# A change to a kernel

A Trainium2 kernel in raw Bass. Each change is traced through the code before it is run; then its result is given, and at the end why.

## The inputs

From the reference program:

~~~python
kernel_name = 'mk_decoder_postln_d1_seqx_r8_61fc00'
~~~

The reference program's inputs, by name, type and shape:

~~~text
x: float32 [4, 256, 256]
ctx_1024: float32 [4, 256, 128]
L0_attn_weight_qkv: float32 [3072, 256]
L0_attn_weight_proj: float32 [256, 2048]
L0_xattn_in_proj_w: float32 [256, 128]
L0_xattn_conv_w: float32 [256, 1, 4]
L0_xattn_conv_b: float32 [256]
L0_xattn_x_proj_w: float32 [40, 256]
L0_xattn_dt_proj_w: float32 [256, 8]
L0_xattn_dt_proj_b: float32 [256]
L0_xattn_A_log: float32 [256, 16]
L0_xattn_D: float32 [256]
L0_ffn_W_up: float32 [256, 256]
L0_ffn_W_down: float32 [256, 256]
L0_ffn_W_gate: float32 [8, 256]
L0_ffn_W_expert: float32 [256, 256]
~~~

## The kernel

This version passes the check below. Parts that the changes do not touch are left out, as marked.

~~~python
from contextlib import ExitStack
import concourse.bass as bass
from concourse import mybir
ALU = mybir.AluOpType
ACT = mybir.ActivationFunctionType
AX = mybir.AxisListType
F32 = mybir.dt.float32
F16 = mybir.dt.float16
BF16 = mybir.dt.bfloat16
I32 = mybir.dt.int32
P = 128
B, S, HID = 4, 256, 256
NH, NKV, D = 16, 4, 128
QPG = NH // NKV
GW = (QPG + 2) * D
NG = B * NKV
T = B * S
KT = HID // P
DM, NS, DC, DTR = 128, 16, 4, 8
DT = 256 // P
NE = 8
# ... lines 22 to 27 stand in the diff
Y_OUT = 1.0 / 256.0
MASKED = -3.0e38
SMALL = 0.01
def batch_group(i):
    return (i // NKV, i % NKV) if isinstance(i, int) else ((i >> 2) & 3, i & 3)
def decoder_kernel(nc, xT, x, wqkvT, wpT, ctxT, inT, conv_w, conv_b, xprojT, dtT, dt_b, A_log, D_skip,
                   upT, downT, gateT, expert, out):
    bc_rows = nc.dram_tensor("bc_rows", (2 * NS, T), F32, kind="Internal").ap()
    with ExitStack() as ctx:
        def sb(name, shape, dt=F32):
            return ctx.enter_context(nc.sbuf_tensor(name, shape, dt))
        def sem(name):
            return ctx.enter_context(nc.semaphore(name))
        xT_f = sb("xT_f", [P, KT, T])
        xT_hi = sb("xT_hi", [P, KT, T], F16)
# ... lines 43 to 49 left out
        resid = sb("resid", [P, B * KT, HID])
# ... lines 51 to 62 left out
        ident = sb("ident", [P, P])
# ... lines 64 to 68 left out
        cb = sb("cb", [P, DT])
        xp_w = sb("xp_w", [P, DT, DTR + 2 * NS])
        dt_w = sb("dt_w", [DTR, 2 * P])
        dtb = sb("dtb", [P, DT])
        a_mat = sb("a_mat", [P, DT, NS])
        d_col = sb("d_col", [P, DT])
        u = sb("u", [P, DT, T])
        dt = sb("dt", [P, DT, T])
        du = sb("du", [P, DT, T])
        y_acc = sb("y_acc", [P, DT, T])
        decay = sb("decay", [P, DT, T])
        drive = sb("drive", [P, DT, T])
        h_st = sb("h_st", [P, DT, B * (S + DC - 1)])
        b_row = sb("b_row", [P, T])
        c_row = sb("c_row", [P, 2, T])
# ... lines 84 to 96 stand in the diff
        top_s = sb("top_s", [P, 2 * B, 1])
        top_r = sb("top_r", [P, 2 * B, 1])
        rw = sb("rw", [P, 2 * B, 2])
        rw_sum = sb("rw_sum", [P, 2 * B, 1])
        ctx_sb = du[:, 0, :]
        x_pad = h_st[:].rearrange("p j (b l) -> p j b l", b=B)
        wq_flat = wqkv_f[:].rearrange("p k n -> p (k n)")
        z_silu = wq_flat[:, 0:2048].rearrange("p (t n) -> p t n", n=HID)
        gated = wq_flat[:, 2048:4096].rearrange("p (t n) -> p t n", n=HID)
        x2T = wq_flat[:, 4096:6144].rearrange("p (k t) -> p k t", k=KT)
        wp_flat = wp_f[:].rearrange("p h n -> p (h n)")
# ... lines 108 to 114 stand in the diff
        ps_pt = [bank[5], bank[6]]
        x_loaded, x_rest_loaded = sem("x_loaded"), sem("x_rest_loaded")
        wq0_loaded, wq1_loaded, wq_loaded = sem("wq0_loaded"), sem("wq1_loaded"), sem("wq_loaded")
        wp0_loaded, wp_loaded = sem("wp0_loaded"), sem("wp_loaded")
        ctx_loaded, cw_loaded, scanw_loaded, late_loaded = sem("ctx_loaded"), sem("cw_loaded"), sem("scanw_loaded"), sem("late_loaded")
        bc_stored, b_loaded, c_loaded, out_stored = sem("bc_stored"), sem("b_loaded"), sem("c_loaded"), sem("out_stored")
        pad_zeroed, consts, consts_b = sem("pad_zeroed"), sem("consts"), sem("consts_b")
        x_hi_done, x_lo_done, x_rest_lo = sem("x_hi_done"), sem("x_lo_done"), sem("x_rest_lo")
        wq_hi_done, wq_lo_done = sem("wq_hi_done"), sem("wq_lo_done")
        wp_hi_done, wp_lo_done = sem("wp_hi_done"), sem("wp_lo_done")
        in_done, pad_done, conv0_done, conv1_done, u_done = (sem("in_done"), sem("pad_done"), sem("conv0_done"),
                                                             sem("conv1_done"), sem("u_done"))
        xp_done, xdbl_done, dtp_done, dt_out = sem("xp_done"), sem("xdbl_done"), sem("dtp_done"), sem("dt_out")
        sp_exp, sp_ln, series0, a_exp, a_done = sem("sp_exp"), sem("sp_ln"), sem("series0"), sem("a_exp"), sem("a_done")
        series1, dt_log, dt_ready, du_done = sem("series1"), sem("dt_log"), sem("dt_ready"), sem("du_done")
        qk_ready, v_ready, qk_hi, qkv_out = sem("qk_ready"), sem("v_ready"), sem("qk_hi"), sem("qkv_out")
        scores_ready, max_done, exp_done = sem("scores_ready"), sem("max_done"), sem("exp_done")
        rsum_ready, probs_ready = sem("rsum_ready"), sem("probs_ready")
# ... lines 133 to 145 stand in the diff
            return bank[3 + unit if isinstance(i, int) and i == 0 else 3]
        block = ctx.enter_context(nc.Block())
        def loop(engine, start, end):
            return nc.Fori(start, end, engines=[engine], hint_back_edge=True)
        @block.sync
        def _(sp):
            xT_v = xT.rearrange("(k p) t -> p k t", p=P)
            wq_v = wqkvT.rearrange("(k p) n -> p k n", p=P)
            wp_v = wpT.rearrange("(h p) n -> p h n", p=P)
            sp.dma_start(ctx_sb, ctxT).then_inc(ctx_loaded, 16)
            sp.dma_start(in_w[:], inT).then_inc(ctx_loaded, 16)
            sp.dma_start(xT_f[:, :, 0:S], xT_v[:, :, 0:S]).then_inc(x_loaded, 16)
            sp.dma_start(wqkv_f[:, :, 0:GW], wq_v[:, :, 0:GW]).then_inc(wq0_loaded, 16)
            sp.dma_start(cw[:], conv_w.rearrange("(j p) k -> p j k", p=P)).then_inc(cw_loaded, 16)
            sp.dma_start(wqkv_f[:, :, GW:2 * GW], wq_v[:, :, GW:2 * GW]).then_inc(wq1_loaded, 16)
            sp.dma_start(wp_f[:, 0:QPG, :], wp_v[:, 0:QPG, :]).then_inc(wp0_loaded, 16)
            with nc.allow_non_contiguous_dma(reason="three short columns"):
                sp.dma_start(cb[:], conv_b.rearrange("(j p) -> p j", p=P)).then_inc(scanw_loaded, 16)
                sp.dma_start(dtb[:], dt_b.rearrange("(j p) -> p j", p=P)).then_inc(scanw_loaded, 16)
                sp.dma_start(d_col[:], D_skip.rearrange("(j p) -> p j", p=P)).then_inc(scanw_loaded, 16)
            sp.dma_start(xp_w[:], xprojT.rearrange("(j p) n -> p j n", p=P)).then_inc(scanw_loaded, 16)
            sp.dma_start(dt_w[:], dtT).then_inc(scanw_loaded, 16)
            sp.dma_start(a_mat[:], A_log.rearrange("(j p) n -> p j n", p=P)).then_inc(scanw_loaded, 16)
            sp.dma_start(wqkv_f[:, :, 2 * GW:], wq_v[:, :, 2 * GW:]).then_inc(wq_loaded, 16)
            sp.dma_start(wp_f[:, QPG:, :], wp_v[:, QPG:, :]).then_inc(wp_loaded, 16)
            sp.dma_start(xT_f[:, :, S:], xT_v[:, :, S:]).then_inc(x_rest_loaded, 16)
# ... lines 172 to 179 stand in the diff
            sp.dma_start(b_row[:], bc_rows[0:1, :].broadcast_to((P, T))).then_inc(b_loaded, 16)
            sp.dma_start(c_row[:, 0, :], bc_rows[NS:NS + 1, :].broadcast_to((P, T))).then_inc(c_loaded, 16)
            sp.wait_ge(c_loaded, 16)
            sp.dma_start(c_row[:, 1, :], bc_rows[NS + 1:NS + 2, :].broadcast_to((P, T))).then_inc(c_loaded, 16)
            with sp.Fori(1, NS - 2, 2) as n:
                for m in range(2):
                    sp.wait_ge(drive_ready, 2 * n + 2 * m)
                    sp.dma_start(b_row[:], bc_rows[bass.ds(n + m, 1), :].broadcast_to((P, T))).then_inc(b_loaded, 16)
                    sp.wait_ge(c_loaded, 16 * n + 16 * (m + 1))
                    sp.wait_ge(hc_ready, 2 * n + 2 * m)
                    sp.dma_start(c_row[:, m, :], bc_rows[bass.ds(n + (NS + 1 + m), 1), :].broadcast_to((P, T))
                                 ).then_inc(c_loaded, 16)
            sp.wait_ge(drive_ready, 2 * NS - 2)
            sp.dma_start(b_row[:], bc_rows[NS - 1:NS, :].broadcast_to((P, T))).then_inc(b_loaded, 16)
            out_v = out.rearrange("b (a p) n -> b p a n", p=P)
            for b in range(B):
                sp.wait_ge(y_ready, 2 * b + 2)
                sp.dma_start(out_v[b], res3[:, 2 * b:2 * b + 2, :]).then_inc(out_stored, 16)
            sp.wait_ge(out_stored, 16 * B)
        @block.tensor
        def _(pe):
            def products(o, lhs, rhs, start=True, stop=True, skip=False):
                n = len(lhs)
                for k in range(n):
                    (lh, ll), (rh, rl) = lhs[k], rhs[k]
# ... lines 205 to 208 left out
            def wq(g, off):
                return [(wqkv_hi[:, k, bass.ds(g * GW + off, D)], wqkv_lo[:, k, bass.ds(g * GW + off, D)]) for k in range(KT)]
            def xt(at, n):
                return [(xT_hi[:, k, bass.ds(at, n)], xT_lo[:, k, bass.ds(at, n)]) for k in range(KT)]
# ... lines 213 to 217 left out
            def k_unit(i):
                b, g = batch_group(i)
                products(ps_qkv(i, 2)[:, 0:S], wq(g, QPG * D), xt(b * S, S)).then_inc(qk_ready, 1)
# ... lines 221 to 296 left out
            def step(i, last=False, at=lambda place: None):
                transposes(i, 0)
                pe.wait_ge(qkv_out, 4 * i + 4)
                transposes(i, 1)
                at("q01")
                if not last:
                    q_unit(i + 1, 0)
                pv(i, 0)
                pv(i, 1)
                at("pv1")
                transposes(i, 2)
                transposes(i, 3)
                if not last:
                    pe.wait_ge(qkv_out, 4 * i + 5)
                    at("q23")
                    q_unit(i + 1, 1)
                at("pr01")
                project(i, 0)
                at("k")
                if not last:
                    pe.wait_ge(qkv_out, 4 * i + 6)
                    k_unit(i + 1)
                pv(i, 2)
                pv(i, 3)
                at("pv3")
                if not last:
                    pe.wait_ge(qkv_out, 4 * i + 7)
                    pe.wait_ge(exp_done, 4 * i + 4)
                    scores(i + 1)
                    at("v")
                    v_unit(i + 1)
                at("pr23")
                project(i, 1)
                at("end")
            def in_step0(place):
                if place == "q01":
                    pe.wait_ge(wq_lo_done, 2)
                elif place == "pr01":
                    pe.wait_ge(wp_lo_done, 1)
                elif place == "v":
                    pe.wait_ge(pt_out, QPG)
# ... lines 338 to 341 left out
                elif place == "end":
                    pe.wait_ge(xdbl_done, 2)
            def in_step1(place):
                if place == "q01":
                    pe.wait_ge(wq_lo_done, 3)
                elif place == "pr01":
                    pe.wait_ge(wp_lo_done, 2)
                elif place == "k":
# ... lines 350 to 410 stand in the diff
                act.wait_ge(in_done, 2 * j + c + 1)
                act.activation(x_pad[:, j, 2 * c:2 * c + 2, DC - 1:],
                               bank[4 + 2 * j + c][:].rearrange("p (b l) -> p b l", b=2), ACT.Copy).then_inc(pad_done, 1)
            def wq_high(g):
                w = slice(g * GW, (g + 1) * GW)
                act.activation(wqkv_hi[:, :, w], wqkv_f[:, :, w], ACT.Copy, scale=W_SCALE).then_inc(wq_hi_done, 1)
            act.wait_ge(x_loaded, 16)
            act.activation(xT_hi[:, :, 0:S], xT_f[:, :, 0:S], ACT.Copy).then_inc(x_hi_done, 1)
# ... lines 419 to 426 left out
            def qk_high(i, unit):
                act.wait_ge(qk_ready, 3 * i + unit + 1)
                o, n = ((q_hi[:, 0:512], 512), (q_hi[:, 512:1024], 512), (k_hi[:], 256))[unit]
                act.activation(o, ps_qkv(i, unit)[:, 0:n], ACT.Copy, scale=QK_OUT).then_inc(qk_hi, 1)
# ... lines 431 to 450 left out
            def scan_decay(n, j):
                act.wait_ge(scan_done, 2 * n + j + 1)
                act.activation(decay[:, j, :].rearrange("p (b l) -> p b l", b=B)[:, :, 1:],
                               dt[:, j, :].rearrange("p (b l) -> p b l", b=B)[:, :, 1:], ACT.Exp,
                               scale=a_mat[:, j, bass.ds(n, 1)]).then_inc(decay_ready, 1)
# ... lines 456 to 461 left out
            def step(i, slot, last=False):
                pt_copy(i, 0)
                pt_copy(i, 1)
                if not last:
                    qk_high(i + 1, 0)
                o_high(i, 0)
                pt_copy(i, 2)
                pt_copy(i, 3)
                if not last:
                    slot("q23")
                    qk_high(i + 1, 1)
                slot("k")
                if not last:
                    qk_high(i + 1, 2)
                slot("o")
                o_high(i, 1)
                if not last:
                    for h in range(QPG):
                        exps(i + 1, h)
                slot("end")
            def in_step0(slot):
                if slot == "k":
# ... lines 484 to 486 left out
                    act.activation(a_mat[:], a_mat[:], ACT.Exp).then_inc(a_exp, 1)
                if slot == "o":
                    act.wait_ge(conv0_done, DC)
                    act.activation(u[:, 0, :], decay[:, 0, :], ACT.Silu, bias=cb[:, 0:1]).then_inc(u_done, 1)
                    act.wait_ge(conv1_done, 2 * DC - 1)
                    act.activation(u[:, 1, :], decay[:, 1, :], ACT.Silu, bias=cb[:, 1:2]).then_inc(u_done, 1)
                if slot == "end":
                    for c in range(2):
                        act.wait_ge(xp_done, c + 1)
                        act.activation(xdbl[:, c * 512:(c + 1) * 512], bank[5 + c][0:DTR + 2 * NS, :],
                                       ACT.Copy).then_inc(xdbl_done, 1)
            def dt_copy(j, c):
                act.wait_ge(dtp_done, 2 * j + c + 1)
                w = slice(c * 512, (c + 1) * 512)
                act.activation(decay[:, j, w], bank[5 + c][:], ACT.Abs, bias=dtb[:, j:j + 1])
                act.activation(du[:, j, w], bank[5 + c][:], ACT.Relu, bias=dtb[:, j:j + 1]).then_inc(dt_out, 1)
            def soft_exp(j):
                act.wait_ge(dt_out, 2 * j + 2)
                act.activation(decay[:, j, :], decay[:, j, :], ACT.Exp, scale=-1.0).then_inc(sp_exp, 1)
            def soft_log(j):
                act.wait_ge(sp_exp, j + 1)
                act.activation(dt[:, j, :], decay[:, j, :], ACT.Ln, bias=1.0).then_inc(sp_ln, 1)
            def in_step1(slot):
                if slot == "k":
# ... lines 511 to 521 stand in the diff
                    soft_log(1)
                    act.preload_act_table(ACT.Exp)
            def in_step3(slot):
                if slot == "k":
                    act.wait_ge(a_done, 1)
                    act.wait_ge(dt_ready, 1)
                if slot == "o":
                    act.wait_ge(dt_ready, 2)
                scan_slots(0)(slot)
            def scan_slots(n):
                return lambda slot: scan_decay(n, "ko".index(slot)) if slot in "ko" else None
            step(0, in_step0)
            step(1, in_step1)
            step(2, in_step2)
            step(LAG, in_step3)
# ... lines 537 to 559 stand in the diff
            dve.tensor_tensor(xT_lo[:, :, 0:S], xT_f[:, :, 0:S], xT_hi[:, :, 0:S], ALU.subtract).then_inc(x_lo_done, 1)
            def wq_low(g):
                dve.wait_ge(wq_hi_done, g + 1)
                w = slice(g * GW, (g + 1) * GW)
                dve.scalar_tensor_tensor(out=wqkv_lo[:, :, w], in0=wqkv_f[:, :, w], scalar=W_SCALE, in1=wqkv_hi[:, :, w],
                                         op0=ALU.mult, op1=ALU.subtract).then_inc(wq_lo_done, 1)
            def wp_low(g):
                dve.wait_ge(wp_hi_done, g + 1)
                w = slice(g * QPG, (g + 1) * QPG)
                dve.scalar_tensor_tensor(out=wp_lo[:, w, :], in0=wp_f[:, w, :], scalar=W_SCALE, in1=wp_hi[:, w, :],
                                         op0=ALU.mult, op1=ALU.subtract).then_inc(wp_lo_done, 1)
            def conv_tap(k):
                acc = decay[:, 0, :].rearrange("p (b l) -> p b l", b=B)
                if k == 0:
# ... lines 574 to 576 left out
                    dve.tensor_scalar(acc, x_pad[:, 0, :, 0:S], cw[:, 0, 0:1], None, ALU.mult).then_inc(conv0_done, 1)
                else:
                    dve.wait_ge(conv0_done, k)
                    dve.scalar_tensor_tensor(out=acc, in0=x_pad[:, 0, :, k:k + S], scalar=cw[:, 0, k:k + 1], in1=acc,
                                             op0=ALU.mult, op1=ALU.add).then_inc(conv0_done, 1)
# ... lines 582 to 596 left out
            def normalise_probs(i, h):
                dve.wait_ge(exp_done, 4 * i + h + 1)
# ... lines 599 to 601 left out
                dve.tensor_scalar(e_sb[:, h, P:], e_sb[:, h, P:], rsum[:, h, 1:2], None, ALU.mult).then_inc(probs_ready, 1)
            def add_projection(i):
                dve.wait_ge(proj_done, 2 * i + 2)
                if not (isinstance(i, int) and i == 0):
                    dve.wait_ge(proj_added, i)
                r = resid[:, bass.ds(batch_group(i)[0] * 2, 2), :].rearrange("p a n -> p (a n)")
                dve.scalar_tensor_tensor(out=r, in0=ps_proj[:], scalar=Y_OUT, in1=r, op0=ALU.mult,
                                         op1=ALU.add).then_inc(proj_added, 1)
            def o_low(i, pair):
                dve.wait_ge(o_hi_done, 2 * i + pair + 1)
                dve.tensor_tensor(o_lo[:, 2 * pair:2 * pair + 2, :].rearrange("p h s -> p (h s)"), ps_o[:],
                                  o_hi[:, 2 * pair:2 * pair + 2, :].rearrange("p h s -> p (h s)"),
                                  ALU.subtract).then_inc(o_lo_done, 1)
            def scan(n, j):
# ... lines 616 to 622 stand in the diff
                dve.wait_ge(scan_done, 2 * n + j + 3)
                dve.wait_ge(c_loaded, 16 * n + 16)
                dve.tensor_tensor(h_st[:, j, 0:T], h_st[:, j, 0:T], c_row[:, bass.ds(n & 1, 1), :].rearrange("p a t -> p (a t)"),
                                  ALU.mult).then_inc(hc_ready, 1)
            conv_tap(0)
            wq_low(0)
# ... lines 629 to 637 left out
            def step(i, slot, last=False):
                normalise_probs(i, 2)
                normalise_probs(i, 3)
                slot(0)
                if not last:
                    qkv_low(i + 1, 0)
                if not (isinstance(i, int) and i == 0):
                    add_projection(i - 1)
                o_low(i, 0)
                slot(1)
                if not last:
                    qkv_low(i + 1, 1)
                slot(2)
                if not last:
                    qkv_low(i + 1, 2)
                slot(3)
                o_low(i, 1)
                if not last:
                    row_max(i + 1)
                    normalise_probs(i + 1, 0)
                    v_copy(i + 1)
                    normalise_probs(i + 1, 1)
# ... lines 660 to 690 left out
            def in_step1(slot):
                if slot == 0:
                    dve.wait_ge(late_loaded, 16 * 5)
# ... lines 694 to 698 left out
            def in_step2(slot):
                if slot == 0:
                    series_of_tile0()
                if slot == 3:
                    softplus(0)
            def in_step3(slot):
                if slot == 1:
                    softplus(1)
                scan_slots(0)(slot)
            def scan_slots(n):
                def slot(s):
                    if s >= 2 or not (isinstance(n, int) and n == 0):
                        (scan, times_c)[s % 2](*((n - 1, 1) if s < 2 else (n, 0)))
                return slot
            step(0, in_step0)
            step(1, in_step1)
            step(2, in_step2)
# ... lines 716 to 764 stand in the diff
                dve.wait_ge(route_exp, b + 1)
                dve.tensor_tensor(top_s[:, two, :], top_e[:, two, 0:1], top_e[:, two, 1:2], ALU.add).then_inc(route, 1)
                dve.wait_ge(route, n + 4)
                dve.reciprocal(top_r[:, two, :], top_s[:, two, :]).then_inc(route, 1)
                dve.wait_ge(route, n + 5)
                dve.tensor_tensor(rw[:, two, :], top_e[:, two, :], top_r[:, two, :].broadcast_to((P, 2, 2)),
# ... lines 771 to 788 stand in the diff
            pool.memset(mask_f[:], 0.0).then_inc(consts, 1)
            pool.memset(mhalf[:], -0.5)
            pool.memset(ident[:], 0.0).then_inc(consts, 1)
            pool.wait_ge(consts, 2)
            pool.affine_select(out=ident[:], in_=ident[:], compare_op=ALU.not_equal, fill=1.0, base=0, pattern=[[-1, P]],
# ... lines 794 to 797 left out
            pool.tensor_copy(ident_b[:], ident[:]).then_inc(consts_b, 1)
            pool.tensor_copy(mask_b[:], mask_f[:]).then_inc(consts_b, 1)
            def wq_high(g):
                w = slice(g * GW, (g + 1) * GW)
                pool.tensor_scalar(wqkv_hi[:, :, w], wqkv_f[:, :, w], W_SCALE, 1.0, ALU.mult, ALU.mult).then_inc(wq_hi_done, 1)
            def wp_high(g):
                w = slice(g * QPG, (g + 1) * QPG)
                pool.tensor_scalar(wp_hi[:, w, :], wp_f[:, w, :], W_SCALE, 1.0, ALU.mult, ALU.mult).then_inc(wp_hi_done, 1)
# ... lines 806 to 833 left out
            for j in range(DT):
                pool.wait_ge(u_done, j + 1)
                pool.tensor_scalar(y_acc[:, j, :], u[:, j, :], d_col[:, j:j + 1], 1.0, ALU.mult, ALU.mult).then_inc(acc_done, 1)
            def dt_u(j):
                pool.wait_ge(dt_ready, j + 1)
                pool.tensor_tensor(du[:, j, :], dt[:, j, :], u[:, j, :], ALU.mult).then_inc(du_done, 1)
            def drive_in(n, j):
                pool.wait_ge(b_loaded, 16 * n + 16)
                pool.wait_ge(scan_done, 2 * n + j + 1)
                pool.tensor_tensor(drive[:, j, :], du[:, j, :], b_row[:], ALU.mult).then_inc(drive_ready, 1)
            def accumulate(n, j):
                pool.wait_ge(hc_ready, 2 * n + j + 1)
                pool.wait_ge(acc_done, 2 * n + j + 1)
                pool.tensor_tensor(y_acc[:, j, :], y_acc[:, j, :], h_st[:, j, 0:T], ALU.add).then_inc(acc_done, 1)
            e, r = decay[:, 1, :], drive[:, 1, :]
            pool.wait_ge(sp_exp, 2)
            pool.tensor_scalar(r, e, 1.0 / 3.0, -0.5, ALU.mult, ALU.add).then_inc(series1, 1)
            pool.wait_ge(series1, 1)
            pool.tensor_tensor(r, r, e, ALU.mult).then_inc(series1, 1)
            pool.wait_ge(series1, 2)
            pool.tensor_scalar(r, r, 1.0, 1.0, ALU.mult, ALU.add).then_inc(series1, 1)
            pool.wait_ge(series1, 3)
            pool.tensor_tensor(r, r, e, ALU.mult).then_inc(series1, 1)
            for j in range(DT):
# ... lines 858 to 877 stand in the diff
    import numpy as np
    import concourse.bacc as bacc
    from concourse.bass_utils import run_bass_kernel_spmd
    x2 = np.asarray(x).reshape(B * S, HID)
    layout = {
        "xT": x2.T, "x": x2, "wqkvT": np.asarray(L0_attn_weight_qkv).T, "wpT": np.asarray(L0_attn_weight_proj).T,
        "ctxT": np.asarray(ctx_1024).reshape(B * S, DM).T, "inT": np.asarray(L0_xattn_in_proj_w).T,
# ... lines 885 to 887 left out
        "gateT": np.asarray(L0_ffn_W_gate).T, "expert": L0_ffn_W_expert,
# ... lines 889 to 899 left out
~~~

## The check

Each version is built for the chip and then run in the instruction-level simulator with its race detector on. The run must end, and the outputs must be finite and agree with the reference within bounds. A version can fail by a data race, a semaphore race, a deadlock, NaN or inf, wrong values, a read of memory that it has not written, or a refusal by the build. The simulator fills memory that was never written with NaN and refuses most reads of bytes that still belong to an earlier tile. The race detector takes semaphore waits and drains, with what follows from them, as order. Queue order serves between TensorE's matmuls and transposes, except in the row-tile case below; on another engine it does not order a compute instruction's write after an earlier compute instruction's read, whatever the distance. It also counts as data races, when nothing orders them, two engines on one PSUM bank and 32-partition quadrant, reads included; two matmuls from different row tiles of one tiling mode into one bank and quadrant; and two Pool instructions in which different Q7 cores both read or both write the same 16 partitions, the cores being counted from each operand's start partition. A wait on an engine's compute instruction covers its earlier compute instructions. Most reads of SBUF or PSUM bytes last written under another tensor's name are refused, padding included.

## Change 1, to the kernel above

~~~diff
--- before.py
+++ after.py
@@ -22,6 +22,8 @@
 EPS = 1e-5
 PE, ACTE, DVE, POOL = (mybir.EngineType.PE, mybir.EngineType.Activation, mybir.EngineType.DVE, mybir.EngineType.Pool)
 LAG = 3
+PE_TILE = DT * (NG - 1 - LAG) - 1
+TILES = DT * NS
 W_SCALE = 64.0
 QK_OUT = float(D) ** -0.25 / W_SCALE
 V_OUT = 1.0 / 16.0
@@ -84,13 +86,13 @@
         xdbl = sb("xdbl", [DTR + 2 * NS, T])
         up_w = sb("up_w", [P, KT, HID])
         down_w = sb("down_w", [P, KT, HID])
-        gate_w = sb("gate_w", [P, KT, NE])
-        exp_w = sb("exp_w", [P, KT, HID])
+        exp_w = sb("exp_w", [P, KT, HID + NE])
         stats = sb("stats", [P, 2 * B, 6])
         mv = sb("mv", [P, 2 * B, 2])
+        rstd = sb("rstd", [P, 2 * B])
         veps = sb("veps", [P, 2 * B])
-        rstd = sb("rstd", [P, 2 * B])
         mhalf = sb("mhalf", [P, 2 * B])
+        shift = sb("shift", [P, 2 * B])
         top = sb("top", [P, 2 * B, 8])
         top_d = sb("top_d", [P, 2 * B, 2])
         top_e = sb("top_e", [P, 2 * B, 2])
@@ -108,7 +110,9 @@
         hidden = wp_flat[:, 0:2048].rearrange("p (k t) -> p k t", k=KT)
         res3 = wp_flat[:, 2048:4096].rearrange("p (t n) -> p t n", n=HID)
         res2 = y_acc[:].rearrange("p j (t n) -> p (j t) n", n=HID)
-        bank = [ctx.enter_context(nc.psum_tensor(f"bank{n}", [P, 512], F32)) for n in range(8)]
+        y_ps = ctx.enter_context(nc.psum_tensor("y_ps", [P, 4, 512], F32))
+        bank = [y_ps[:, n, :] for n in range(4)]
+        bank += [ctx.enter_context(nc.psum_tensor(f"bank{n}", [P, 512], F32))[:] for n in range(4, 8)]
         ps_s0 = bank[0][:].rearrange("p (h t) -> p h t", h=QPG)
         ps_s1 = [bank[1 + n][:].rearrange("p (h t) -> p h t", h=2) for n in range(2)]
         ps_proj, ps_o = bank[4], bank[7]
@@ -133,13 +137,14 @@
         pt_ready, pt_out = sem("pt_ready"), sem("pt_out")
         pv_done, o_hi_done, o_lo_done = sem("pv_done"), sem("o_hi_done"), sem("o_lo_done")
         proj_done, proj_added = sem("proj_done"), sem("proj_added")
-        decay_ready, drive_ready, scan_done, hc_ready, acc_done = (sem("decay_ready"), sem("drive_ready"), sem("scan_done"),
-                                                                   sem("hc_ready"), sem("acc_done"))
-        st_done, mv_done, veps_done, rstd_done = sem("st_done"), sem("mv_done"), sem("veps_done"), sem("rstd_done")
+        decay_ready, drive_ready, scan_done, hc_ready, acc_done, ysum_done = (
+            sem("decay_ready"), sem("drive_ready"), sem("scan_done"), sem("hc_ready"), sem("acc_done"), sem("ysum_done"))
+        st_done, mv_done, veps_done = sem("st_done"), sem("mv_done"), sem("veps_done")
+        rstd_done, shift_done = sem("rstd_done"), sem("shift_done")
         x1_ready, z_ready, gated_ready, gT_ready, res2_ready = (sem("x1_ready"), sem("z_ready"), sem("gated_ready"),
                                                                 sem("gT_ready"), sem("res2_ready"))
         x2_ready, x2T_ps, x2T_ready = sem("x2_ready"), sem("x2T_ps"), sem("x2T_ready")
-        up_done, relu_done, gates_done, moe_done = sem("up_done"), sem("relu_done"), sem("gates_done"), sem("moe_done")
+        up_done, relu_done, expert_done, down_done = sem("up_done"), sem("relu_done"), sem("expert_done"), sem("down_done")
         route, route_exp, mix_done, res3_ready, y_ready = (sem("route"), sem("route_exp"), sem("mix_done"),
                                                            sem("res3_ready"), sem("y_ready"))
         def ps_qkv(i, unit):
@@ -172,8 +177,8 @@
             sp.dma_start(resid[:], x.rearrange("(t p) n -> p t n", p=P)).then_inc(late_loaded, 16)
             sp.dma_start(up_w[:], upT.rearrange("(k p) n -> p k n", p=P)).then_inc(late_loaded, 16)
             sp.dma_start(down_w[:], downT.rearrange("(k p) n -> p k n", p=P)).then_inc(late_loaded, 16)
-            sp.dma_start(gate_w[:], gateT.rearrange("(k p) n -> p k n", p=P)).then_inc(late_loaded, 16)
-            sp.dma_start(exp_w[:], expert.rearrange("(k p) n -> p k n", p=P)).then_inc(late_loaded, 16)
+            sp.dma_start(exp_w[:, :, HID:], gateT.rearrange("(k p) n -> p k n", p=P)).then_inc(late_loaded, 16)
+            sp.dma_start(exp_w[:, :, 0:HID], expert.rearrange("(k p) n -> p k n", p=P)).then_inc(late_loaded, 16)
             sp.wait_ge(xdbl_done, 2)
             sp.dma_start(bc_rows, xdbl[DTR:, :]).then_inc(bc_stored, 16)
             sp.wait_ge(bc_stored, 16)
@@ -350,61 +355,95 @@
                     pe.wait_ge(pt_out, 2 * QPG)
                     dt_proj(0, 0)
                     dt_proj(0, 1)
-                elif place == "v":
-                    pe.wait_ge(dt_out, 1)
+                elif place == "end":
+                    pe.wait_ge(dt_out, 2)
+                    pe.wait_ge(wq_lo_done, NKV)
+                    pe.wait_ge(wp_lo_done, NKV)
+                    pe.wait_ge(x_rest_lo, 2)
+            def in_step2(place):
+                if place == "k":
+                    pe.wait_ge(pt_out, 3 * QPG)
                     dt_proj(1, 0)
-                    pe.wait_ge(dt_out, 2)
                     dt_proj(1, 1)
                 elif place == "end":
                     pe.wait_ge(dt_out, 4)
-                    pe.wait_ge(wq_lo_done, NKV)
-                    pe.wait_ge(wp_lo_done, NKV)
-                    pe.wait_ge(x_rest_lo, 2)
+            def in_last_step(place):
+                if place == "k":
+                    add_tile(PE_TILE)
+                elif place == "pr23":
+                    add_tile(PE_TILE + 1)
             step(0, at=in_step0)
             step(1, at=in_step1)
-            with loop(PE, 2, NG - 1) as i:
+            step(2, at=in_step2)
+            with loop(PE, 3, NG - 1) as i:
                 step(i)
-            step(NG - 1, last=True)
+            def add_tile(m):
+                j = m % DT
+                if m < PE_TILE + DT:
+                    pe.wait_ge(exp_done, 4 * NG)
+                    pe.wait_ge(qkv_out, 4 * NG)
+                pe.wait_ge(hc_ready, m + 1)
+                for c in range(2):
+                    a = pe.matmul(y_ps[:, 2 * j + c, :], ident[:], h_st[:, j, c * 512:(c + 1) * 512],
+                                  start=m < PE_TILE + DT, stop=m >= TILES - DT)
+                a.then_inc(ysum_done, 1)
+            step(NG - 1, last=True, at=in_last_step)
+            pe.wait_ge(acc_done, DT + PE_TILE)
+            for j in range(DT):
+                for c in range(2):
+                    pe.matmul(y_ps[:, 2 * j + c, :], ident[:], y_acc[:, j, c * 512:(c + 1) * 512], start=False, stop=False)
+            for m in range(PE_TILE + 2, TILES):
+                add_tile(m)
             pe.wait_ge(late_loaded, 16 * 5)
+            pe.wait_ge(proj_added, NG)
             for b in range(B):
                 pe.wait_ge(gated_ready, b + 1)
                 for a in range(2):
                     for j in range(2):
-                        m = pe.transpose(bank[b][:, a * HID + j * P:a * HID + (j + 1) * P],
+                        m = pe.transpose(bank[4 + b][:, a * HID + j * P:a * HID + (j + 1) * P],
                                          gated[:, 2 * b + j, a * P:(a + 1) * P], ident[:])
                 m.then_inc(gT_ready, 1)
-            pe.wait_ge(proj_added, NG)
-            for b in range(B):
+            def x2_transposes(b):
                 pe.wait_ge(x2_ready, 2 * b + 2)
                 for k in range(KT):
                     for a in range(2):
-                        m = pe.transpose(bank[4 + b][:, k * S + a * P:k * S + (a + 1) * P],
+                        m = pe.transpose(bank[b][:, k * S + a * P:k * S + (a + 1) * P],
                                          res2[:, 2 * b + a, k * P:(k + 1) * P], ident[:])
                 m.then_inc(x2T_ps, 1)
-            for b in range(B):
+            def up(b):
                 pe.wait_ge(x2T_ready, b + 1)
                 for o in range(2):
                     for k in range(KT):
-                        m = pe.matmul(bank[b][:, o * S:(o + 1) * S], up_w[:, k, o * P:(o + 1) * P],
+                        m = pe.matmul(bank[4 + b][:, o * S:(o + 1) * S], up_w[:, k, o * P:(o + 1) * P],
                                       x2T[:, k, b * S:(b + 1) * S], start=k == 0, stop=k == KT - 1)
                 m.then_inc(up_done, 1)
-                for t in range(2 * b, 2 * b + 2):
+            def expert_and_down(b):
+                for t in (2 * b, 2 * b + 1):
+                    if t < 4:
+                        pe.wait_ge(x2T_ready, t + 1)
+                    else:
+                        pe.wait_ge(mix_done, 4 * ((t - 4) // 2) + t % 2 + 1)
                     for k in range(KT):
-                        m = pe.matmul(bank[4][:, t * NE:(t + 1) * NE], x2T[:, k, t * P:(t + 1) * P], gate_w[:, k, :],
+                        m = pe.matmul(bank[t % 4][:, 0:HID + NE], x2T[:, k, t * P:(t + 1) * P], exp_w[:, k, :],
                                       start=k == 0, stop=k == KT - 1)
-                m.then_inc(gates_done, 1)
-            for t in range(2 * B):
-                o = bank[(5, 6, 7, 0, 1, 2)[t % 6]]
-                pe.wait_ge(relu_done, t // 2 + 1 if t < 6 else B)
-                if t == 3:
-                    pe.wait_ge(relu_done, 3)
-                if t >= 6:
-                    pe.wait_ge(mix_done, 2 * (t - 5))
-                for k in range(KT):
-                    pe.matmul(o[:, 0:HID], hidden[:, k, t * P:(t + 1) * P], down_w[:, k, :], start=k == 0, stop=k == KT - 1)
-                for k in range(KT):
-                    m = pe.matmul(o[:, HID:], x2T[:, k, t * P:(t + 1) * P], exp_w[:, k, :], start=k == 0, stop=k == KT - 1)
-                m.then_inc(moe_done, 1)
+                    m.then_inc(expert_done, 1)
+                pe.wait_ge(relu_done, b + 1)
+                for t in (2 * b, 2 * b + 1):
+                    for k in range(KT):
+                        m = pe.matmul(bank[4 + b][:, (t % 2) * HID:(t % 2 + 1) * HID], hidden[:, k, t * P:(t + 1) * P],
+                                      down_w[:, k, :], start=k == 0, stop=k == KT - 1)
+                m.then_inc(down_done, 1)
+            x2_transposes(0)
+            x2_transposes(1)
+            up(0)
+            x2_transposes(2)
+            up(1)
+            x2_transposes(3)
+            up(2)
+            expert_and_down(0)
+            up(3)
+            for b in range(1, B):
+                expert_and_down(b)
         @block.scalar
         def _(act):
             def pad(j, c):
@@ -511,11 +550,10 @@
                     dt_copy(0, 0)
                     dt_copy(0, 1)
                     soft_exp(0)
-                if slot == "end":
+            def in_step2(slot):
+                if slot == "k":
                     dt_copy(1, 0)
                     dt_copy(1, 1)
-            def in_step2(slot):
-                if slot == "q23":
                     soft_exp(1)
                 if slot == "o":
                     soft_log(0)
@@ -537,23 +575,52 @@
             with loop(ACTE, LAG + 1, NG - 1) as i:
                 step(i, scan_slots(i - LAG))
             step(NG - 1, scan_slots(NG - 1 - LAG), last=True)
-            for n in range(NS - LAG, NS):
+            def x1(b):
+                act.wait_ge(shift_done, b + 1)
+                for t in (2 * b, 2 * b + 1):
+                    act.activation(resid[:, t, :], resid[:, t, :], ACT.Identity, bias=shift[:, t:t + 1],
+                                   scale=rstd[:, t:t + 1]).then_inc(x1_ready, 1)
+            for n in range(NG - LAG, NS):
                 for j in range(DT):
                     scan_decay(n, j)
+                if n == NG - LAG:
+                    x1(0)
+                    x1(1)
+                elif n == NS - 2:
+                    x1(2)
+                    x1(3)
             for b in range(B):
                 act.wait_ge(x1_ready, 2 * b + 2)
                 act.activation(z_silu[:, 2 * b:2 * b + 2, :], resid[:, 2 * b:2 * b + 2, :], ACT.Silu).then_inc(z_ready, 1)
-            for b in range(B):
+            act.preload_act_table(ACT.Exp)
+            def x2T_copy(b):
                 act.wait_ge(x2T_ps, b + 1)
-                act.activation(x2T[:, :, b * S:(b + 1) * S], bank[4 + b][:].rearrange("p (k s) -> p k s", k=KT),
+                act.activation(x2T[:, :, b * S:(b + 1) * S], bank[b].rearrange("p (k s) -> p k s", k=KT),
                                ACT.Copy).then_inc(x2T_ready, 1)
-            for b in range(B):
+            def relu(b):
                 act.wait_ge(up_done, b + 1)
-                act.activation(hidden[:, :, b * S:(b + 1) * S], bank[b][:].rearrange("p (k s) -> p k s", k=KT),
+                act.activation(hidden[:, :, b * S:(b + 1) * S], bank[4 + b].rearrange("p (k s) -> p k s", k=KT),
                                ACT.Relu).then_inc(relu_done, 1)
-            for b in range(B):
+            def route_exps(b):
                 act.wait_ge(route, 7 * b + 3)
                 act.activation(top_e[:, 2 * b:2 * b + 2, :], top_d[:, 2 * b:2 * b + 2, :], ACT.Exp).then_inc(route_exp, 1)
+            def last_norm(b):
+                act.wait_ge(shift_done, B + b + 1)
+                for t in (2 * b, 2 * b + 1):
+                    act.activation(res3[:, t, :], res3[:, t, :], ACT.Identity, bias=shift[:, t:t + 1],
+                                   scale=rstd[:, t:t + 1]).then_inc(y_ready, 1)
+            x2T_copy(0)
+            x2T_copy(1)
+            relu(0)
+            x2T_copy(2)
+            relu(1)
+            x2T_copy(3)
+            relu(2)
+            route_exps(0)
+            relu(3)
+            for b in range(1, B):
+                route_exps(b)
+                last_norm(b - 1)
         @block.vector
         def _(dve):
             dve.wait_ge(x_hi_done, 1)
@@ -616,7 +683,10 @@
                 m = 2 * n + j
                 dve.wait_ge(decay_ready, m + 1)
                 dve.wait_ge(drive_ready, m + 1)
-                dve.wait_ge(acc_done, m + 1)
+                if isinstance(m, int) and m >= PE_TILE + DT:
+                    dve.wait_ge(ysum_done, m - DT - PE_TILE + 1)
+                else:
+                    dve.wait_ge(acc_done, m + 1)
                 dve.tensor_tensor_scan(h_st[:, j, 0:T], decay[:, j, :], drive[:, j, :], 0.0, ALU.mult,
                                        ALU.add).then_inc(scan_done, 1)
             def times_c(n, j):
@@ -716,49 +786,59 @@
             step(LAG, in_step3)
             with loop(DVE, LAG + 1, NG - 1) as i:
                 step(i, scan_slots(i - LAG))
-            step(NG - 1, scan_slots(NG - 1 - LAG), last=True)
-            add_projection(NG - 1)
-            dve.wait_ge(proj_added, NG)
-            for n in range(NS - LAG, NS):
-                for s in range(4):
-                    scan_slots(n)(s)
-            scan(NS - 1, 1)
-            times_c(NS - 1, 1)
-            def moments(buf, nth, ready=None, per=1):
-                for t in range(2 * B):
-                    if ready is not None:
-                        dve.wait_ge(ready, (t // per) + 1)
+            def batch_moments(buf, nth, b, with_shift):
+                n, two = B * nth + b, slice(2 * b, 2 * b + 2)
+                for t in (2 * b, 2 * b + 1):
                     dve.bn_stats(stats[:, t, :], buf[:, t, :]).then_inc(st_done, 1)
-                    if t % 2:
-                        dve.wait_ge(st_done, 8 * nth + t + 1)
-                        for s in (t - 1, t):
-                            dve.bn_aggr(mv[:, s, :], stats[:, s, :]).then_inc(mv_done, 1)
-            def normalise(buf, nth, done):
-                for t in range(2 * B):
-                    dve.wait_ge(rstd_done, 4 * nth + t // 2 + 1)
+                dve.wait_ge(st_done, 2 * n + 2)
+                for t in (2 * b, 2 * b + 1):
+                    dve.bn_aggr(mv[:, t, :], stats[:, t, :]).then_inc(mv_done, 1)
+                dve.wait_ge(mv_done, 2 * n + 2)
+                dve.tensor_scalar(veps[:, two], mv[:, two, 1], EPS, None, ALU.add).then_inc(veps_done, 1)
+                if with_shift:
+                    dve.wait_ge(rstd_done, n + 1)
+                    dve.scalar_tensor_tensor(out=shift[:, two], in0=mv[:, two, 0], scalar=-1.0, in1=rstd[:, two],
+                                             op0=ALU.mult, op1=ALU.mult).then_inc(shift_done, 1)
+            def normalise(buf, nth, b, done):
+                dve.wait_ge(rstd_done, B * nth + b + 1)
+                for t in (2 * b, 2 * b + 1):
                     dve.tensor_scalar(buf[:, t, :], buf[:, t, :], mv[:, t, 0:1], rstd[:, t:t + 1], ALU.subtract,
                                       ALU.mult).then_inc(done, 1)
-            moments(resid, 0)
-            normalise(resid, 0, x1_ready)
-            dve.wait_ge(acc_done, 2 * NS + 2)
+            def in_last_step(slot):
+                scan_slots(NG - 1 - LAG)(slot)
+                if slot == 2:
+                    batch_moments(resid, 0, 0, True)
+                    batch_moments(resid, 0, 1, True)
+            step(NG - 1, in_last_step, last=True)
+            batch_moments(resid, 0, 2, True)
+            for m in range(PE_TILE + 2, TILES):
+                n, j = divmod(m, DT)
+                scan(n, j)
+                times_c(n, j)
+                if m == PE_TILE + 3:
+                    add_projection(NG - 1)
+                    dve.wait_ge(proj_added, NG)
+                    batch_moments(resid, 0, 3, True)
+            dve.wait_ge(ysum_done, TILES - PE_TILE)
+            gate_in = y_ps[:].rearrange("p (j c) (b l) -> p (c b) j l", j=DT, b=2)
             for b in range(B):
                 dve.wait_ge(z_ready, b + 1)
-                dve.tensor_tensor(gated[:, 2 * b:2 * b + 2, :], y_acc[:, :, b * S:(b + 1) * S], z_silu[:, 2 * b:2 * b + 2, :],
+                dve.tensor_tensor(gated[:, 2 * b:2 * b + 2, :], gate_in[:, b, :, :], z_silu[:, 2 * b:2 * b + 2, :],
                                   ALU.mult).then_inc(gated_ready, 1)
-            dve.wait_ge(gated_ready, B)
             dve.wait_ge(x1_ready, 2 * B)
             for b in range(B):
+                two = slice(2 * b, 2 * b + 2)
                 dve.wait_ge(gT_ready, b + 1)
-                dve.tensor_tensor(res2[:, 2 * b:2 * b + 2, :], bank[b][:].rearrange("p (a n) -> p a n", a=2),
-                                  resid[:, 2 * b:2 * b + 2, :], ALU.add).then_inc(res2_ready, 1)
-            moments(res2, 1, res2_ready, 2)
-            normalise(res2, 1, x2_ready)
+                dve.tensor_tensor(res2[:, two, :], bank[4 + b].rearrange("p (a n) -> p a n", a=2),
+                                  resid[:, two, :], ALU.add).then_inc(res2_ready, 1)
+                dve.wait_ge(res2_ready, b + 1)
+                batch_moments(res2, 1, b, False)
+                normalise(res2, 1, b, x2_ready)
             for b in range(B):
-                n = 7 * b
-                two = slice(2 * b, 2 * b + 2)
-                dve.wait_ge(gates_done, B)
+                n, two = 7 * b, slice(2 * b, 2 * b + 2)
                 for t in (2 * b, 2 * b + 1):
-                    dve.max(top[:, t, :], bank[4][:, t * NE:(t + 1) * NE]).then_inc(route, 1)
+                    dve.wait_ge(expert_done, t + 1)
+                    dve.max(top[:, t, :], bank[t % 4][:, HID:HID + NE]).then_inc(route, 1)
                 dve.wait_ge(route, n + 2)
                 dve.tensor_tensor(top_d[:, two, :], top[:, two, 0:2], top[:, two, 0:1].broadcast_to((P, 2, 2)),
                                   ALU.subtract).then_inc(route, 1)
@@ -771,18 +851,20 @@
                                   ALU.mult).then_inc(route, 1)
                 dve.wait_ge(route, n + 6)
                 dve.tensor_tensor(rw_sum[:, two, :], rw[:, two, 0:1], rw[:, two, 1:2], ALU.add).then_inc(route, 1)
-            dve.wait_ge(x2_ready, 2 * B)
-            for t in range(2 * B):
-                o = bank[(5, 6, 7, 0, 1, 2)[t % 6]]
-                dve.wait_ge(moe_done, t + 1)
-                dve.wait_ge(route, 7 * (t // 2) + 7)
-                dve.scalar_tensor_tensor(out=res3[:, t, :], in0=o[:, HID:], scalar=rw_sum[:, t, :], in1=res2[:, t, :],
-                                         op0=ALU.mult, op1=ALU.add).then_inc(mix_done, 1)
-                dve.wait_ge(mix_done, 2 * t + 1)
-                dve.tensor_tensor(res3[:, t, :], o[:, 0:HID], res3[:, t, :], ALU.add).then_inc(mix_done, 1)
-            dve.wait_ge(mix_done, 4 * B)
-            moments(res3, 2)
-            normalise(res3, 2, y_ready)
+                dve.wait_ge(route, n + 7)
+                dve.wait_ge(x2_ready, 2 * b + 2)
+                for t in (2 * b, 2 * b + 1):
+                    dve.scalar_tensor_tensor(out=res3[:, t, :], in0=bank[t % 4][:, 0:HID], scalar=rw_sum[:, t, :],
+                                             in1=res2[:, t, :], op0=ALU.mult, op1=ALU.add).then_inc(mix_done, 1)
+                dve.wait_ge(down_done, b + 1)
+                dve.wait_ge(mix_done, 4 * b + 2)
+                for t in (2 * b, 2 * b + 1):
+                    dve.tensor_tensor(res3[:, t, :], bank[4 + b][:, (t % 2) * HID:(t % 2 + 1) * HID], res3[:, t, :],
+                                      ALU.add).then_inc(mix_done, 1)
+                dve.wait_ge(mix_done, 4 * b + 4)
+                batch_moments(res3, 2, b, b < B - 1)
+                if b == B - 1:
+                    normalise(res3, 2, b, y_ready)
         @block.gpsimd
         def _(pool):
             pool.memset(x_pad[:, :, :, 0:DC - 1], 0.0).then_inc(pad_zeroed, 1)
@@ -858,20 +940,24 @@
                 dt_u(j)
                 pool.wait_ge(du_done, j + 1)
                 drive_in(0, j)
-            with loop(POOL, 0, NS - 1) as n:
+            def inverse_std(nth, b):
+                n, two = B * nth + b, slice(2 * b, 2 * b + 2)
+                pool.wait_ge(veps_done, n + 1)
+                pool.tensor_tensor(rstd[:, two], veps[:, two], mhalf[:, two], ALU.pow).then_inc(rstd_done, 1)
+            last = PE_TILE // DT
+            with loop(POOL, 0, last) as n:
                 for j in range(DT):
                     accumulate(n, j)
                     drive_in(n + 1, j)
-            for j in range(DT):
-                accumulate(NS - 1, j)
-            for nth in range(3):
-                for b in range(B):
-                    n = 4 * nth + b
-                    two = slice(2 * b, 2 * b + 2)
-                    pool.wait_ge(mv_done, 2 * n + 2)
-                    pool.tensor_scalar(veps[:, two], mv[:, two, 1], EPS, None, ALU.add).then_inc(veps_done, 1)
-                    pool.wait_ge(veps_done, n + 1)
-                    pool.tensor_tensor(rstd[:, two], veps[:, two], mhalf[:, two], ALU.pow).then_inc(rstd_done, 1)
+            accumulate(last, 0)
+            for n in range(last, NS - 1):
+                for j in range(DT):
+                    drive_in(n + 1, j)
+                    if n + 1 == NG - LAG + 1 and j == 0:
+                        for b in range(B - 1):
+                            inverse_std(0, b)
+            for b in range(B - 1, 3 * B):
+                inverse_std(*divmod(b, B))
 def kernel(x, ctx_1024, L0_attn_weight_qkv, L0_attn_weight_proj, L0_xattn_in_proj_w, L0_xattn_conv_w, L0_xattn_conv_b,
            L0_xattn_x_proj_w, L0_xattn_dt_proj_w, L0_xattn_dt_proj_b, L0_xattn_A_log, L0_xattn_D, L0_ffn_W_up, L0_ffn_W_down,
            L0_ffn_W_gate, L0_ffn_W_expert):
~~~

### Trace

1. Hunks in order.
 - Constants: `PE_TILE = 2*(16-1-3)-1 = 23` and `TILES = 32`.
 - SBUF: `gate_w` folds into `exp_w` (264 columns); `shift` is new (32 bytes per partition).
 - PSUM: banks 0-3 become `y_ps` [P,4,512]; banks 4-7 stay separate.
 - Semaphores: new `ysum_done`, `shift_done`, `expert_done`, `down_done`; `gates_done` and `moe_done` go.
 - SP: the gate and expert loads go into slices of `exp_w`.
 - PE: `dt_proj(1, ·)` moves from step 1 to step 2; tiles 23-31 of y are summed by identity matmuls in `y_ps`; the FFN tail is reordered and re-banked.
 - ACT: `dt_copy(1, ·)` and `soft_exp(1)` move to step 2 slot "k"; layer-norm applications `x1` and `last_norm` are added.
 - DVE: `scan` waits on `ysum_done` for m >= 25; `batch_moments` replaces `moments`, with two calls inside the last step; the tail is regrouped by batch.
 - Pool: `accumulate` stops at tile 22; `inverse_std` is now called between `drive_in` calls.

2. Space and loads. Gate columns move from one tensor to another of equal total, and `shift` adds 32 bytes. PSUM is still 4+4 banks of 2 KiB. Five increments on `late_loaded` still make 80 = `16 * 5`. The two `exp_w` DMAs write disjoint columns 256-263 and 0-255.

3. Does the moved `dt_proj(1, ·)` collide in banks 5 and 6 with the transposes? PE at step 2 "k" waits `pt_out` >= 12, which covers all four copies of group 2. The earlier dt copies are covered by `pe.wait_ge(dt_out, 2)` at the end of step 1. The next transposes follow `pe.wait_ge(dt_out, 4)`. On ACT, `dt_copy(1, ·)` at step 2 "k" comes after the four `pt_copy` calls and the first `o_high`, so PE can reach "k" first. `soft_exp(1)` raises `sp_exp` to 2 there, which is what Pool's `pool.wait_ge(sp_exp, 2)` needs. No cycle is visible.

4. Are banks 0-3 free at `add_tile(23)`? It waits `exp_done` 64 and `qkv_out` 64. The exponentials of group 15 are the last score readers, and the four `qkv_out` units per group times 16 give 64. Both first-start tiles, 23 (banks 2,3) and 24 (banks 0,1), carry these waits because m < 25. Each matmul covers a whole bank, so `start` clears only its own bank.

5. Accumulation counts. `acc_done` starts at 2 from the `d_col` product, and `accumulate` of tile m raises it to m+3. Pool accumulates tiles 0-21 in `loop(POOL, 0, 11)` and 22 by `accumulate(last, 0)`, so `acc_done` ends at 25 = `DT + PE_TILE`. `scan` of tile 24 needs 25, which is met. `scan` of tile 25 needs `ysum_done` 1, given by `add_tile(23)`; tile 31 needs 7, given by tile 29. The last total is 9 = `TILES - PE_TILE`. In the loop n reaches at most 11, so the largest register-valued tile is 22 and the `acc_done` branch is right there.

6. DVE order in the last step, with `scan_slots(12)`: slot 0 runs `scan(11, 1)` (tile 23), slot 1 `times_c(11, 1)`, slot 2 `scan(12, 0)` (tile 24), then at once `batch_moments(resid, 0, 0, True)` and `batch_moments(resid, 0, 1, True)`. Slot 3 is `times_c(12, 0)`. Tiles 25 onward are scanned only in the `for m in range(PE_TILE + 2, TILES)` loop after the step.

7. What does the first moment call wait for? With `with_shift` true and n = 0 it raises `veps_done` and then runs `dve.wait_ge(rstd_done, 1)`. `rstd_done` is raised only by Pool's `inverse_std`. So DVE stands in slot 2 until Pool reaches `inverse_std(0, 0)`.

8. Where is Pool then? After `accumulate(11, 0)` it runs `for n in range(11, 15)`: `drive_in(12, 0)`, `drive_in(12, 1)`, `drive_in(13, 0)`, `drive_in(13, 1)`, `drive_in(14, 0)`, and so on. The call is under `if n + 1 == NG - LAG + 1 and j == 0`. NG - LAG + 1 = 16 - 3 + 1 = 14, so n = 13 and `inverse_std` runs after `drive_in(14, 0)`.

9. Can Pool get there while DVE stands still? `drive_in(n, j)` waits `scan_done >= 2n+j+1`. For (14, 0) that is 29. `times_c(13, 0)` waits `2*13+0+3 = 29` for its own `scan(13, 0)`, so 29 is the completion of tile 26; the offset of two comes from increments in lines left out, but the printed `times_c` threshold fixes its meaning. At slot 2 DVE has completed tile 24, for which `times_c(12, 0)` names 27. `drive_in(12, 0)` needs 25, `drive_in(12, 1)` needs 26, `drive_in(13, 0)` needs 27: all these pass. `drive_in(13, 1)` needs 28, which is `scan(12, 1)`, tile 25. Pool stops already there, before `drive_in(14, 0)`.

10. Does another engine break the ring? `scan(12, 1)` stands after the moments on DVE's own queue, and VectorE issues in strict FIFO by the Trainium skill's TensorE page on matmul and the clock gate. `scan_done` for tiles 25 and 26 has no other source, since `scan` is a DVE instruction. ACT supplies only `decay_ready`, and SP only `b_row`. PE meanwhile stops at `add_tile(24)`, which wants `hc_ready` 25 from slot 3. DVE waits for Pool's `rstd_done`; Pool waits for DVE's tile 25. The ring is closed on every schedule.

11. Remaining places. `gate_in` splits `y_ps` as (c b), giving batch 2c+b, matching the token order. `x2_transposes(b)` reuse bank b after `x2_ready`, which follows DVE's gating reads. `expert_and_down` rewrites bank t%4 from t = 4 after `mix_done` 1, 2, 5, 6, the two residual reads of each earlier batch. These all lie after the ring and do not decide.

12. Weighing. Nothing before step 15 shows a build refusal or a race in the printed lines. The certain fault is the ring between `dve.wait_ge(rstd_done, n + 1)` in the last step and `pool.wait_ge(scan_done, 2 * n + j + 1)` ahead of `inverse_std`. The forecast is that the run stops in a deadlock, with DVE, Pool and PE waiting and the output never stored.

Verdict before the run: it deadlocks (chance of passing: 3 in 100).

### Result

The version deadlocked.

~~~text
DeadlockException: Deadlock detected!
simulate(): machine quiescent with 60 timeline(s) still parked — deadlock:
  core 0 I-1055: parked on SemWait { wait: SyncWait { sync_type: semaphore, id: 162, ant_name: Some("hc_ready"), wait_mode: sem_ge_imm, wait_value: Some(25), wait_reg: None }, receive_overhead_ns: 29 }
  core 0 I-1587: parked on SemWait { wait: SyncWait { sync_type: semaphore, id: 161, ant_name: Some("scan_done"), wait_mode: sem_ge_imm, wait_value: Some(28), wait_reg: None }, receive_ove
~~~

## Trying a fix

Steps 7 to 10 found it: `scan_done` 28 is Pool's `drive_in(13, 1)`, `hc_ready` 25 PE's tile 24; the message is cut there. `inverse_std` must follow `drive_in(13, 0)`; batch 3's, `drive_in(14, 0)`, as DVE waits after tile 26. Separately, `y_ready` now mixes ACT and DVE increments.

~~~diff
--- before.py
+++ after.py
@@ -865,4 +865,5 @@
                 batch_moments(res3, 2, b, b < B - 1)
                 if b == B - 1:
+                    dve.wait_ge(y_ready, 2 * B - 2)
                     normalise(res3, 2, b, y_ready)
         @block.gpsimd
@@ -954,8 +955,10 @@
                 for j in range(DT):
                     drive_in(n + 1, j)
-                    if n + 1 == NG - LAG + 1 and j == 0:
+                    if n + 1 == NG - LAG and j == 0:
                         for b in range(B - 1):
                             inverse_std(0, b)
-            for b in range(B - 1, 3 * B):
+                    elif n + 1 == NG - LAG + 1 and j == 0:
+                        inverse_std(0, B - 1)
+            for b in range(B, 3 * B):
                 inverse_std(*divmod(b, B))
 def kernel(x, ctx_1024, L0_attn_weight_qkv, L0_attn_weight_proj, L0_xattn_in_proj_w, L0_xattn_conv_w, L0_xattn_conv_b,
~~~

`drive_in(13, 0)` needs `scan_done` 27, tile 24; `drive_in(14, 0)` needs 29, tile 26. Both scans precede the matching DVE wait, so both rings open. The twelve `inverse_std` calls keep their order. The added wait puts DVE's two `y_ready` increments after ACT's six, which SP's wait for 6 counts; ACT's last two need only `shift_done` 7, raised earlier. The remaining risk is a race or wrong value in the tail, which the failed run never reached. Chance of passing: 83 in 100.

The patched version passed the check.

The pass confirms that moving `inverse_std` opens both rings; the added `y_ready` wait was not tested alone, and the patched version was not run on a chip. Three corrections: "`scan_done` 28 is Pool's" fits ACT's `scan_decay(13, 1)` too, and "must follow" is too strong, since by the printed waits an earlier Pool place, such as after `drive_in(12, 1)` for batches 0 to 2, would also work (not run). ACT's last two increments do not need only `shift_done` 7: they also stand behind `route_exps(3)`, which waits for `route` 24, and DVE raises that ahead of the added wait too. The patch cures the fault, but Pool now awaits batch 2's `veps_done` before `drive_in(13, 1)`.

## Why change 1 failed

A wait can end only if the increments that it counts do not depend on work behind it in its own queue. The rule is in the code's waits. The Trainium skill's hang guide lists unsatisfiable semaphore waits as a cause, and its PSUM page calls the VectorE and GpSimdE queues strict FIFO, so a chip would be expected to hang too (not run). Before the change, the moments followed every scan.

The trace in hindsight. The forecast was right; steps 6 to 10 decided it. In step 10, "SP only `b_row`" is false: SP also loads `c_row`, on which `times_c` waits through `c_loaded`; the ring stands regardless. Step 11 missed a second ring, which the failing run did not reach: `batch_moments(resid, 0, 3, True)` after tile 26 needs `rstd_done` 4, while Pool called `inverse_std(0, 3)` only after `drive_in(15, 1)`, and `drive_in(14, 1)` already needs `scan_done` 30, tile 27.

The trace also passed over `y_ready`: DVE's two increments were ordered neither after SP's wait for 6 nor after ACT's `last_norm(2)`. By the rule for waits that is a semaphore race, though no run showed it. The patched version passed with steps 3, 4 and 11's lines unchanged.

To carry over. When work that needs another engine's answer is moved, list what that engine must pass on its own in-order queue before it answers, and check that none of those waits depends, directly or through another engine, on work behind the asking wait.
